# A change to a kernel

A Trainium2 kernel in Tile for eight cores. Each change is traced through the code before it is run; then its result is given, and at the end why.

## The inputs

From the reference program:

~~~python
kernel_name = 'mk_adj_resnorm_d1_adj_r2_6542ea'
_drawn_inputs = setup_float32
def setup_float32(seed: int=0):
    np.random.seed(seed)
    _w = jnp.asarray
    def _rec_inputs():
        import jax
        import jax.numpy as jnp
        _gk = jax.random.key(0)
        x = -8.776e-05 + 1 * jax.random.normal(jax.random.fold_in(_gk, 1), (10000, 128), jnp.float32)
        _a = jax.random.bernoulli(jax.random.fold_in(_gk, 2), 0.0002, (10000, 10000))
        _a = jnp.logical_or(_a, jnp.eye(10000, dtype=bool))
        _af = _a.astype(jnp.float32)
        _af = _af * jax.random.uniform(jax.random.fold_in(_gk, 3), (10000, 10000), jnp.float32, 0.05, 1)
        adj = _af
        return (x, adj)
    x, adj = _rec_inputs()
    def _L0_gnn_setup():
        import jax, jax.numpy as jnp
        import numpy as np
        N_USER = 10000
        N_ITEM = 10000
        HID = 128
        key = jax.random.key(0)
        k1, k2, k3, k4, k5, k6, k7 = jax.random.split(key, 7)
        scale = 1.0 / np.sqrt(HID)
        return {'user_feat': jax.random.normal(k1, (N_USER, HID), dtype=jnp.float32), 'item_feat': jax.random.normal(k2, (N_ITEM, HID), dtype=jnp.float32), 'adj': jax.random.uniform(k3, (N_USER, N_ITEM), dtype=jnp.float32), 'W_item': jax.random.uniform(k4, (HID, HID), dtype=jnp.float32, minval=-scale, maxval=scale), 'b_item': jax.random.uniform(k5, (HID,), dtype=jnp.float32, minval=-scale, maxval=scale), 'W_user': jax.random.uniform(k6, (HID, HID), dtype=jnp.float32, minval=-scale, maxval=scale), 'b_user': jax.random.uniform(k7, (HID,), dtype=jnp.float32, minval=-scale, maxval=scale)}
    _L0_gnn_all = _L0_gnn_setup()
    _L0_gnn_in = {k: v for k, v in _L0_gnn_all.items() if k in ('item_feat', 'W_item', 'b_item', 'W_user', 'b_user')}
    del _L0_gnn_all
    return {'x': x, 'adj': adj, 'L0_gnn_item_feat': _L0_gnn_in['item_feat'], 'L0_gnn_W_item': _L0_gnn_in['W_item'], 'L0_gnn_b_item': _L0_gnn_in['b_item'], 'L0_gnn_W_user': _L0_gnn_in['W_user'], 'L0_gnn_b_user': _L0_gnn_in['b_user']}
def setup_float32(seed=0):
    import zlib
    import numpy as np
    out = dict(_drawn_inputs(seed))
    spreads = {}
    factors = {}
    for name, (base, spread) in spreads.items():
        noise = np.random.default_rng([zlib.crc32(name.encode()), seed]).standard_normal(out[name].shape)
        drawn = base * np.exp(spread * noise) if base else spread * noise
        out[name] = jnp.asarray(drawn.astype(out[name].dtype))
    for name, factor in factors.items():
        out[name] = (out[name] * factor).astype(out[name].dtype)
    return out
def setup_inputs():
    return {k: jnp.asarray(v).astype(jnp.bfloat16) for k, v in setup_float32(0).items()}
~~~

## The kernel

This version passes the check below.

~~~python
import concourse.bass as bass
import concourse.tile as tile
from concourse import mybir
from concourse.masks import make_identity
from concourse.replica_groups import get_cc_xor_peer_info
BF = mybir.dt.bfloat16
F32 = mybir.dt.float32
U32 = mybir.dt.uint32
ALU = mybir.AluOpType
ACTF = mybir.ActivationFunctionType
ENG = mybir.EngineType
NC = 10
PW = 127
P0 = 1000 - 7 * PW
NQ = 1250
NB = 20
JF = NQ // 64
W = NB * 64
EPS = 1e-5
PIECES = [(0, 3), (3, 6), (6, 8), (8, 10)]
SWAPS = [(0, 2), (2, 4), (4, 6), (6, 8), (8, 10)]
ORDER = [(t[0], int(t[1])) for t in "s0 s1 s2 o0 s3 o1 s4 o2 s5 o3 s6 o4 s7 o5 s8 o6 s9 o7 o8 o9".split()]
GROUPS = {0: [("s", 0, 4)], 2: [("o", 0, 4)], 5: [("s", 4, 8)], 10: [("o", 4, 8)], 13: [("s", 8, 10)]}
LATE = ("o", 8, 10)
CUTS = {18: (0, 10, 20), 19: (0, 10, 20)}
def input_shard_spec():
    return {"adj": (None, "hbm"), "L0_gnn_item_feat": ("hbm", None)}
def kernel(tc, ins, outs):
    nc = tc.nc
    item = ins["L0_gnn_item_feat"]
    adj = ins["adj"].rearrange("(P c) f -> P c f", c=NC)
    x = ins["x"].rearrange("(P c) d -> P (c d)", c=NC)
    out = outs[0].rearrange("(P c) d -> P c d", c=NC)
    with (
        tc.sbuf_pool(name="const", bufs=1) as cpool,
        tc.sbuf_pool(name="trp", bufs=4) as tpool,
        tc.sbuf_pool(name="work", bufs=2) as wpool,
        tc.psum_pool(name="acc", bufs=3) as accp,
        tc.psum_pool(name="pst", bufs=2) as pst,
    ):
        w_it = cpool.tile([128, 128], BF, name="w_it")
        w_us = cpool.tile([128, 128], BF, name="w_us")
        b_it = cpool.tile([128, 128], BF, name="b_it")
        b_row = cpool.tile([1, 128], BF, name="b_row")
        b_us = cpool.tile([1, 128], BF, name="b_us")
        ring = cpool.tile([128, 8, 3 * W], BF, name="ring")
        bbuf = {t: [cpool.tile([128, 4, W], BF, name=f"bbuf_{t}{i}") for i in range(2)] for t in "so"}
        it = ring[:, 6:8, :].rearrange("p k f -> p (k f)")[:, 0 : NB * 256].rearrange("p (j d) -> p j d", d=256)
        nc.vector.memset(it[:, JF, :], 0.0)
        nc.vector.memset(bbuf["s"][0][:].bitcast(U32), 0)
        nc.scalar.dma_start(out=w_it[:], in_=ins["L0_gnn_W_item"][:, :])
        for j0, j1 in ((0, 8), (8, JF)):
            for q in range(4):
                src = item[q * NQ + 64 * j0 : q * NQ + 64 * j1, :].rearrange("(j c b) d -> c j (b d)", c=32, b=2)
                nc.sync.dma_start(out=it[32 * q : 32 * q + 32, j0:j1, :], in_=src)
        rest = (NQ - 64 * JF) // 2
        for q in range(4):
            src = item[q * NQ + 64 * JF : (q + 1) * NQ, :].rearrange("(c b) d -> c (b d)", b=2)
            nc.gpsimd.dma_start(out=it[32 * q : 32 * q + rest, JF, :], in_=src)
        nc.gpsimd.dma_start(out=b_row[:], in_=ins["L0_gnn_b_item"].rearrange("(o d) -> o d", o=1))
        pid = nc.partition_id()
        place_o = (pid + 7) % 8
        place_s = (pid + 8 - (pid % 2) * 2) % 8
        base = {"o": place_o * PW, "s": place_s * PW}
        high = {"o": (place_o % 7) * PW + P0, "s": (place_s % 7) * PW + P0}
        full = {"o": pid != 0, "s": pid != 1}
        is0 = pid == 0
        ident = cpool.tile([128, 128], BF, name="ident")
        make_identity(nc, ident[:])
        ones = cpool.tile([1, 128], BF, name="ones")
        nc.gpsimd.memset(ones[:], 1.0)
        eps = cpool.tile([128, 1], F32, name="eps")
        nc.gpsimd.memset(eps[:], EPS)
        xs = cpool.tile([128, NC, 128], BF, name="xs")
        nc.gpsimd.memset(xs[96:128, :, :], 0.0)
        xf = xs[:].rearrange("p c d -> p (c d)")
        nc.gpsimd.dma_start(out=w_us[:], in_=ins["L0_gnn_W_user"][:, :])
        nc.gpsimd.dma_start(out=b_us[:], in_=ins["L0_gnn_b_user"].rearrange("(o d) -> o d", o=1))
        nc.gpsimd.dma_start(out=xf[0:P0, :], in_=x[bass.ds(base["o"], P0), :])
        nc.gpsimd.dma_start(out=xf[P0:PW, :], in_=x[bass.ds(high["o"], PW - P0), :], cond=full["o"])
        def cuts(k):
            c = CUTS.get(k, (0, NB))
            return list(zip(c, c[1:]))
        def place(k, j0, j1):
            return ring[:, k % 8, 192 * j0 : 192 * j1].rearrange("p (g f) -> p g f", g=3)
        for k in range(6):
            nc.gpsimd.memset(place(k, 0, NB)[:, :, NQ:], 0.0)
        for t, i in (("o", 0), ("s", 1), ("o", 1)):
            nc.gpsimd.memset(bbuf[t][i][:].bitcast(U32), 0)
        where = {}
        def load_b(t, c0, c1, eng=nc.sync, after=None):
            i = sum(1 for key in where if key[0] == t and key[1] in starts[t]) % 2
            for c in range(c0, c1):
                where[t, c] = bbuf[t][i][:, c - c0, :]
            for q in range(4):
                for r0, r1, b, kw in ((0, P0 - 96, base[t] + 96, {}), (P0 - 96, PW - 96, high[t], {"cond": full[t]})):
                    d = eng.dma_start(out=bbuf[t][i][32 * q + r0 : 32 * q + r1, 0 : c1 - c0, 0:NQ],
                                      in_=adj[bass.ds(b, r1 - r0), c0:c1, q * NQ : (q + 1) * NQ], **kw)
                    if after is not None:
                        tc.add_manual_dep(d.ins, after.ins.name,
                                          mybir.DependencyInfo(mybir.DependencyClass.Sync, mybir.DependencyReason.DATA),
                                          reason="not before its time")
        starts = {t: {c0 for g in [*GROUPS.values(), [LATE]] for u, c0, _ in g if u == t} for t in "so"}
        def load(k):
            if k >= len(ORDER):
                return
            for g in GROUPS.get(k, ()):
                load_b(*g)
            t, c = ORDER[k]
            for j0, j1 in cuts(k):
                dst = place(k, j0, j1)
                f0, f1 = 64 * j0, min(64 * j1, NQ)
                if j0 and j1 == NB:
                    nc.gpsimd.memset(dst[:, :, f1 - f0 :], 0.0)
                for q in range(4):
                    src = adj[bass.ds(base[t], 96), c, q * NQ + f0 : q * NQ + f1].rearrange("(g r) f -> r g f", r=32)
                    nc.sync.dma_start(out=dst[32 * q : 32 * q + 32, :, 0 : f1 - f0], in_=src)
        def transpose_to(dst, srcs):
            ps = pst.tile([128, 1024], BF, name="ps_t")
            for i, s in enumerate(srcs):
                nc.tensor.transpose(ps[:, 128 * i : 128 * i + 128], s, ident[:])
            nc.scalar.copy(dst, ps[:, : 128 * len(srcs)])
        wT = cpool.tile([128, 256], BF, name="wT")
        h = cpool.tile([128, 2 * NB, 128], BF, name="h")
        xT = cpool.tile([128, NC, 128], BF, name="xT")
        res = cpool.tile([128, NC, 128], BF, name="res")
        mine = cpool.tile([128, NC, 128], BF, name="mine")
        theirs = cpool.tile([128, NC, 128], BF, name="theirs")
        every = cpool.tile([128, 7, NC, 128], BF, name="every")
        with tc.collective(replica_groups=[list(range(8))], shared_outs=[theirs[:], every[:]],
                           sems=len(SWAPS) + len(PIECES)) as cc:
            itv = it.rearrange("p j (b d) -> p (j b) d", b=2)
            def make_h():
                transpose_to(wT[:, 0:128], [w_it[:]])
                ps = pst.tile([128, 512], F32, name="ps_h")
                nc.tensor.matmul(ps[:, 0:128], ones[:], b_row[:], start=True, stop=True)
                nc.scalar.copy(b_it[:], ps[:, 0:128])
                held = []
                for k in range(0, 2 * NB + 8, 8):
                    if k < 2 * NB:
                        itT = wpool.tile([128, 1024], BF, name="itT")
                        transpose_to(itT[:], [itv[:, k + i, :] for i in range(8)])
                        held.append((k, itT))
                    if k == 0:
                        continue
                    k0, it0 = held.pop(0)
                    for m in range(0, 8, 4):
                        ps = pst.tile([128, 512], F32, name="ps_h")
                        for i in range(4):
                            nc.tensor.matmul(ps[:, 128 * i : 128 * (i + 1)], it0[:, 128 * (m + i) : 128 * (m + i + 1)],
                                             wT[:, 0:128], start=True, stop=True)
                        nc.vector.tensor_tensor(h[:, k0 + m : k0 + m + 4, :], ps[:].rearrange("p (a d) -> p a d", d=128),
                                                b_it[:].unsqueeze(1).to_broadcast([128, 4, 128]), op=ALU.add)
                for k in (6, 7):
                    nc.gpsimd.memset(place(k, 0, NB)[:, :, NQ:], 0.0)
            def make_xT():
                transpose_to(wT[:, 128:256], [w_us[:]])
                for c0, c1 in ((0, 5), (5, 10)):
                    transpose_to(xT[:, c0:c1, :].rearrange("p a d -> p (a d)"), [xs[:, c, :] for c in range(c0, c1)])
            hv = h[:].rearrange("p (j b) d -> p j b d", b=2)
            def swap(si):
                c0, c1 = SWAPS[si]
                sem = cc.sems[si]
                for arm in tc.SwitchCoreId([ENG.Pool], n=128):
                    peer = get_cc_xor_peer_info(arm.logical, 1)
                    cc.remote_dma(theirs[:, c0:c1, :], mine[:, c0:c1, :], remote_sem=sem,
                                  pid=peer.peer_pid, routing_id=peer.peer_routing_id,
                                  dma_engine_mask=peer.peer_dma_mask)
                    cc.wait_inc(sem, bin(peer.peer_dma_mask).count("1"), acquire=[theirs[:, c0:c1, :]])
            def send(pi):
                c0, c1 = PIECES[pi]
                sem = cc.sems[len(SWAPS) + pi]
                for arm in tc.SwitchCoreId([ENG.Pool], n=128):
                    rank = arm.logical % 8
                    if rank:
                        peer = get_cc_xor_peer_info(arm.logical, rank)
                        cc.remote_dma(every[:, rank - 1, c0:c1, :], res[:, c0:c1, :], remote_sem=sem,
                                      pid=peer.peer_pid, routing_id=peer.peer_routing_id,
                                      dma_engine_mask=peer.peer_dma_mask)
                    else:
                        got = sum(bin(get_cc_xor_peer_info(arm.logical + r, r).peer_dma_mask).count("1")
                                  for r in range(1, 8))
                        cc.wait_inc(sem, got, acquire=[every[:, :, c0:c1, :]])
            def store(pi):
                c0, c1 = PIECES[pi]
                last = pi == len(PIECES) - 1
                nc.sync.dma_start(out=out[0 : 7 * PW, c0:c1, :].rearrange("(r p) c d -> p r (c d)", p=PW),
                                  in_=every[0:PW, :, c0:c1, :].rearrange("p r c d -> p r (c d)"), cond=is0)
                (nc.scalar if last else nc.sync).dma_start(out=out[7 * PW : 1000, c0:c1, :], in_=res[0:P0, c0:c1, :], cond=is0)
            def finish_steps(ci, acc):
                last = ci == NC - 1
                y = wpool.tile([128, 128], F32, name="y")
                st = wpool.tile([128, 6], F32, name="st")
                mv = wpool.tile([128, 2], F32, name="mv")
                rstd = wpool.tile([128, 2], F32, name="rstd")
                yield nc.vector.scalar_tensor_tensor(y[:], acc[:, 0:128], 0.0, xs[:, ci, :], op0=ALU.max, op1=ALU.add)
                yield nc.vector.bn_stats(st[:], y[:])
                nc.vector.bn_aggr(mv[:], st[:])
                nc.scalar.activation(rstd[:, 0:1], mv[:, 1:2], ACTF.Sqrt, bias=eps[:], scale=1.0)
                yield mv
                nc.vector.reciprocal(rstd[:, 0:1], rstd[:, 0:1])
                if last:
                    nc.vector.tensor_scalar(res[:, ci, :], y[:], mv[:, 0:1], rstd[:, 0:1],
                                            op0=ALU.subtract, op1=ALU.mult)
                else:
                    nc.vector.scalar_tensor_tensor(rstd[:, 1:2], mv[:, 0:1], -1.0, rstd[:, 0:1],
                                                   op0=ALU.mult, op1=ALU.mult)
                    nc.scalar.activation(res[:, ci, :], y[:], ACTF.Identity, bias=rstd[:, 1:2], scale=rstd[:, 0:1])
                for pi, (_, c1) in enumerate(PIECES):
                    if c1 == ci + 1:
                        send(pi)
                        stores.append([pi, 3])
            lns, stores = [], []
            def ln(i=len(ORDER) * 2, late=False):
                if lns and (lns[0][1] < i or lns[0][1] == i and late) and next(lns[0][0], None) is None:
                    lns.pop(0)
            parts = [(k, j0, j1) for k in range(len(ORDER)) for j0, j1 in cuts(k)]
            ts = []
            def flip_b(i):
                lead = 1 if parts[i][0] < 18 <= parts[min(i + 2, len(parts) - 1)][0] else 2
                while len(ts) < min(i + 1 + lead, len(parts)):
                    k, j0, j1 = parts[len(ts)]
                    t = tpool.tile([128, NB, 4, 32], U32, name="t")
                    ts.append(t)
                    a = where[ORDER[k]][:, 64 * j0 : 64 * j1].bitcast(U32)
                    nc.vector.transpose(t[:, 0 : j1 - j0, 3, :], a.rearrange("p (j c) -> p j c", c=32))
            def flip_a(t, k, j0, j1):
                return nc.vector.transpose(t[:, 0 : j1 - j0, 0:3, :].rearrange("p j g r -> p g j r"),
                                    place(k, j0, j1).bitcast(U32).rearrange("p g (j c) -> p g j c", c=32))
            with tc.manual_schedule(engines={ENG.DVE, ENG.PE, ENG.SP}):
                make_h()
                load(0)
                load(1)
                flip_b(-1)
                for i, (k, j0, j1) in enumerate(parts):
                    kind, c = ORDER[k]
                    if j0 == 0:
                        load(k + 2)
                        if k == 2:
                            make_xT()
                        acc = accp.tile([128, 512], F32, name="acc")
                        if kind == "o":
                            nc.tensor.matmul(acc[:, 0:128], ones[:], b_us[:], start=True, stop=False)
                            nc.tensor.matmul(acc[:, 0:128], xT[:, c, :], wT[:, 128:256], start=False, stop=False)
                    for e in stores:
                        e[1] -= 1
                    while stores and stores[0][1] < 0:
                        store(stores.pop(0)[0])
                    if kind == "o" and j1 == NB:
                        nc.tensor.matmul(acc[:, 0:128], ident[:], theirs[:, c, :], start=False, stop=False)
                    t = ts[i]
                    done = flip_a(t, k, j0, j1)
                    if k == 13:
                        load_b(*LATE, eng=nc.gpsimd, after=done)
                    if i < len(parts) - 1:
                        ln(i)
                    flip_b(i)
                    if i < len(parts) - 1:
                        ln(i, True)
                    tv = t[:].rearrange("p j g r -> p j (g r)").bitcast(BF).rearrange("p j (u b) -> p j u b", b=2)
                    for j in range(j0, j1):
                        for b in range(2):
                            nc.tensor.matmul(acc[:, 0:128], tv[:, j - j0, :, b], hv[:, j, b, :],
                                             start=(kind == "s" and j == 0 and b == 0), stop=(j == NB - 1 and b == 1))
                    if j1 == NB and kind == "o":
                        lns.append((finish_steps(c, acc), i + 1))
                    elif j1 == NB:
                        nc.scalar.copy(mine[:, c, :], acc[:, 0:128])
                        for si, (_, c1) in enumerate(SWAPS):
                            if c1 == c + 1:
                                swap(si)
                while lns:
                    ln()
                for pi, _ in stores:
                    store(pi)
~~~

## The check

Each version is built for the chip and then run in the instruction-level simulator with its race detector on. The run must end, and the outputs must be finite and agree with the reference within bounds. A version can fail by a data race, a semaphore race, a deadlock, NaN or inf, wrong values, a read of memory that it has not written, or a refusal by the build. The simulator fills memory that was never written with NaN and refuses most reads of bytes that still belong to an earlier tile. Tile gives a tile its slot at its first write; tiles of one tag take their slots in the order in which the code first writes them, while other ready work may be reordered; a deadlock over slots is found when the kernel is built.

## Change 1, to the kernel above

~~~diff
--- before.py
+++ after.py
@@ -14,15 +14,17 @@
 P0 = 1000 - 7 * PW
 NQ = 1250
 NB = 20
-JF = NQ // 64
+JH = NB // 2
 W = NB * 64
+LEFT = NQ - 32 * 2 * JH
+VALID = [(0, JH, 32), (JH, JH + LEFT % (2 * JH) // 2, LEFT // (2 * JH) + 1), (JH + LEFT % (2 * JH) // 2, NB, LEFT // (2 * JH))]
 EPS = 1e-5
 PIECES = [(0, 3), (3, 6), (6, 8), (8, 10)]
-SWAPS = [(0, 2), (2, 4), (4, 6), (6, 8), (8, 10)]
-ORDER = [(t[0], int(t[1])) for t in "s0 s1 s2 o0 s3 o1 s4 o2 s5 o3 s6 o4 s7 o5 s8 o6 s9 o7 o8 o9".split()]
-GROUPS = {0: [("s", 0, 4)], 2: [("o", 0, 4)], 5: [("s", 4, 8)], 10: [("o", 4, 8)], 13: [("s", 8, 10)]}
-LATE = ("o", 8, 10)
-CUTS = {18: (0, 10, 20), 19: (0, 10, 20)}
+SWAPS = [(0, 2), (2, 4), (4, 6), (6, 8), (9, 10), (8, 9)]
+ORDER = [(t[0], int(t[1])) for t in "s0 s1 s2 o0 s3 o1 s4 o2 s5 o3 s6 o4 s7 o5 s9 o6 s8 o9 o7 o8".split()]
+GROUPS = {0: [("s", 0, 4)], 2: [("o", 0, 4)], 5: [("s", 5, 9)], 10: [("o", 5, 9)]}
+ON_PE = (4, 9)
+CUTS = {18: (0, JH, NB), 19: (0, JH, NB)}
 def input_shard_spec():
     return {"adj": (None, "hbm"), "L0_gnn_item_feat": ("hbm", None)}
 def kernel(tc, ins, outs):
@@ -36,27 +38,32 @@
         tc.sbuf_pool(name="trp", bufs=4) as tpool,
         tc.sbuf_pool(name="work", bufs=2) as wpool,
         tc.psum_pool(name="acc", bufs=3) as accp,
-        tc.psum_pool(name="pst", bufs=2) as pst,
+        tc.psum_pool(name="pst", bufs=3) as pst,
+        tc.psum_pool(name="psh", bufs=2) as psh,
     ):
         w_it = cpool.tile([128, 128], BF, name="w_it")
         w_us = cpool.tile([128, 128], BF, name="w_us")
         b_it = cpool.tile([128, 128], BF, name="b_it")
+        b_part = [cpool.tile([128, 128], BF, name=f"b_part{i}") for i in range(2)]
+        mask = cpool.tile([128, 2], F32, name="mask")
         b_row = cpool.tile([1, 128], BF, name="b_row")
         b_us = cpool.tile([1, 128], BF, name="b_us")
         ring = cpool.tile([128, 8, 3 * W], BF, name="ring")
         bbuf = {t: [cpool.tile([128, 4, W], BF, name=f"bbuf_{t}{i}") for i in range(2)] for t in "so"}
         it = ring[:, 6:8, :].rearrange("p k f -> p (k f)")[:, 0 : NB * 256].rearrange("p (j d) -> p j d", d=256)
-        nc.vector.memset(it[:, JF, :], 0.0)
+        nc.vector.memset(it[:, JH:NB, :].bitcast(U32), 0)
         nc.vector.memset(bbuf["s"][0][:].bitcast(U32), 0)
         nc.scalar.dma_start(out=w_it[:], in_=ins["L0_gnn_W_item"][:, :])
-        for j0, j1 in ((0, 8), (8, JF)):
+        for i, nc_ in ((0, 32), (1, LEFT // (2 * JH))):
             for q in range(4):
-                src = item[q * NQ + 64 * j0 : q * NQ + 64 * j1, :].rearrange("(j c b) d -> c j (b d)", c=32, b=2)
-                nc.sync.dma_start(out=it[32 * q : 32 * q + 32, j0:j1, :], in_=src)
-        rest = (NQ - 64 * JF) // 2
+                i0 = q * NQ + i * 64 * JH
+                src = item[i0 : i0 + nc_ * 2 * JH, :].rearrange("(c i) d -> c (i d)", c=nc_)
+                nc.sync.dma_start(out=it[32 * q : 32 * q + nc_, JH * i : JH * (i + 1), :].rearrange("p j f -> p (j f)"), in_=src)
+        rest = LEFT % (2 * JH)
         for q in range(4):
-            src = item[q * NQ + 64 * JF : (q + 1) * NQ, :].rearrange("(c b) d -> c (b d)", b=2)
-            nc.gpsimd.dma_start(out=it[32 * q : 32 * q + rest, JF, :], in_=src)
+            src = item[(q + 1) * NQ - rest : (q + 1) * NQ, :].rearrange("(o i) d -> o (i d)", o=1)
+            p = 32 * q + LEFT // (2 * JH)
+            nc.gpsimd.dma_start(out=it[p : p + 1, JH : JH + rest // 2, :].rearrange("p j f -> p (j f)"), in_=src)
         nc.gpsimd.dma_start(out=b_row[:], in_=ins["L0_gnn_b_item"].rearrange("(o d) -> o d", o=1))
         pid = nc.partition_id()
         place_o = (pid + 7) % 8
@@ -85,33 +92,39 @@
             return ring[:, k % 8, 192 * j0 : 192 * j1].rearrange("p (g f) -> p g f", g=3)
         for k in range(6):
             nc.gpsimd.memset(place(k, 0, NB)[:, :, NQ:], 0.0)
+        nc.gpsimd.memset(place(7, 0, NB)[:, 1:, NQ:], 0.0)
         for t, i in (("o", 0), ("s", 1), ("o", 1)):
             nc.gpsimd.memset(bbuf[t][i][:].bitcast(U32), 0)
         where = {}
-        def load_b(t, c0, c1, eng=nc.sync, after=None):
+        def load_b(t, c0, c1):
             i = sum(1 for key in where if key[0] == t and key[1] in starts[t]) % 2
             for c in range(c0, c1):
                 where[t, c] = bbuf[t][i][:, c - c0, :]
             for q in range(4):
                 for r0, r1, b, kw in ((0, P0 - 96, base[t] + 96, {}), (P0 - 96, PW - 96, high[t], {"cond": full[t]})):
-                    d = eng.dma_start(out=bbuf[t][i][32 * q + r0 : 32 * q + r1, 0 : c1 - c0, 0:NQ],
+                    nc.sync.dma_start(out=bbuf[t][i][32 * q + r0 : 32 * q + r1, 0 : c1 - c0, 0:NQ],
                                       in_=adj[bass.ds(b, r1 - r0), c0:c1, q * NQ : (q + 1) * NQ], **kw)
-                    if after is not None:
-                        tc.add_manual_dep(d.ins, after.ins.name,
-                                          mybir.DependencyInfo(mybir.DependencyClass.Sync, mybir.DependencyReason.DATA),
-                                          reason="not before its time")
-        starts = {t: {c0 for g in [*GROUPS.values(), [LATE]] for u, c0, _ in g if u == t} for t in "so"}
+        def rows(t):
+            return bbuf[t][0][:].rearrange("p k f -> p (k f)").rearrange("p (h q f) -> p h q f", h=2, q=4)
+        def load_rows(t, c):
+            for i in range(2):
+                f0, f1 = 64 * JH * i, min(64 * JH * (i + 1), NQ)
+                for r0, r1, b, kw in ((0, P0, base[t], {}), (P0, PW, high[t], {"cond": full[t]})):
+                    src = adj[bass.ds(b, r1 - r0), c, :].rearrange("p (q f) -> p q f", q=4)[:, :, f0:f1]
+                    nc.sync.dma_start(out=rows(t)[r0:r1, i, :, 0 : f1 - f0], in_=src, **kw)
+        starts = {t: {c0 for g in GROUPS.values() for u, c0, _ in g if u == t} for t in "so"}
         def load(k):
             if k >= len(ORDER):
                 return
             for g in GROUPS.get(k, ()):
                 load_b(*g)
             t, c = ORDER[k]
+            if c in ON_PE:
+                load_rows(t, c)
+                return
             for j0, j1 in cuts(k):
                 dst = place(k, j0, j1)
                 f0, f1 = 64 * j0, min(64 * j1, NQ)
-                if j0 and j1 == NB:
-                    nc.gpsimd.memset(dst[:, :, f1 - f0 :], 0.0)
                 for q in range(4):
                     src = adj[bass.ds(base[t], 96), c, q * NQ + f0 : q * NQ + f1].rearrange("(g r) f -> r g f", r=32)
                     nc.sync.dma_start(out=dst[32 * q : 32 * q + 32, :, 0 : f1 - f0], in_=src)
@@ -132,27 +145,35 @@
             itv = it.rearrange("p j (b d) -> p (j b) d", b=2)
             def make_h():
                 transpose_to(wT[:, 0:128], [w_it[:]])
-                ps = pst.tile([128, 512], F32, name="ps_h")
+                ps = psh.tile([128, 512], F32, name="ps_h")
                 nc.tensor.matmul(ps[:, 0:128], ones[:], b_row[:], start=True, stop=True)
                 nc.scalar.copy(b_it[:], ps[:, 0:128])
+                biases = [b_it]
+                for m, (_, _, n) in enumerate(VALID[1:]):
+                    nc.vector.tensor_reduce(mask[:, m : m + 1], ident[:].rearrange("p (q c) -> p q c", c=32)[:, :, 0:n],
+                                            axis=mybir.AxisListType.XY, op=ALU.add)
+                    nc.vector.tensor_scalar(b_part[m][:], b_it[:], mask[:, m : m + 1], None, op0=ALU.mult)
+                    biases.append(b_part[m])
                 held = []
                 for k in range(0, 2 * NB + 8, 8):
                     if k < 2 * NB:
-                        itT = wpool.tile([128, 1024], BF, name="itT")
+                        itT = wpool.tile([128, 1024], BF, name="itT", bufs=3)
                         transpose_to(itT[:], [itv[:, k + i, :] for i in range(8)])
                         held.append((k, itT))
                     if k == 0:
                         continue
                     k0, it0 = held.pop(0)
                     for m in range(0, 8, 4):
-                        ps = pst.tile([128, 512], F32, name="ps_h")
+                        ps = psh.tile([128, 512], F32, name="ps_h")
                         for i in range(4):
                             nc.tensor.matmul(ps[:, 128 * i : 128 * (i + 1)], it0[:, 128 * (m + i) : 128 * (m + i + 1)],
                                              wT[:, 0:128], start=True, stop=True)
-                        nc.vector.tensor_tensor(h[:, k0 + m : k0 + m + 4, :], ps[:].rearrange("p (a d) -> p a d", d=128),
-                                                b_it[:].unsqueeze(1).to_broadcast([128, 4, 128]), op=ALU.add)
-                for k in (6, 7):
-                    nc.gpsimd.memset(place(k, 0, NB)[:, :, NQ:], 0.0)
+                        pv = ps[:].rearrange("p (a d) -> p a d", d=128)
+                        for (v0, v1, _), bias in zip(VALID, biases):
+                            a0, a1 = max(2 * v0, k0 + m), min(2 * v1, k0 + m + 4)
+                            if a0 < a1:
+                                nc.vector.tensor_tensor(h[:, a0:a1, :], pv[:, a0 - k0 - m : a1 - k0 - m, :],
+                                                        bias[:].unsqueeze(1).to_broadcast([128, a1 - a0, 128]), op=ALU.add)
             def make_xT():
                 transpose_to(wT[:, 128:256], [w_us[:]])
                 for c0, c1 in ((0, 5), (5, 10)):
@@ -188,7 +209,7 @@
                                   in_=every[0:PW, :, c0:c1, :].rearrange("p r c d -> p r (c d)"), cond=is0)
                 (nc.scalar if last else nc.sync).dma_start(out=out[7 * PW : 1000, c0:c1, :], in_=res[0:P0, c0:c1, :], cond=is0)
             def finish_steps(ci, acc):
-                last = ci == NC - 1
+                last = ci == ORDER[-1][1]
                 y = wpool.tile([128, 128], F32, name="y")
                 st = wpool.tile([128, 6], F32, name="st")
                 mv = wpool.tile([128, 2], F32, name="mv")
@@ -206,11 +227,14 @@
                     nc.vector.scalar_tensor_tensor(rstd[:, 1:2], mv[:, 0:1], -1.0, rstd[:, 0:1],
                                                    op0=ALU.mult, op1=ALU.mult)
                     nc.scalar.activation(res[:, ci, :], y[:], ACTF.Identity, bias=rstd[:, 1:2], scale=rstd[:, 0:1])
-                for pi, (_, c1) in enumerate(PIECES):
-                    if c1 == ci + 1:
-                        send(pi)
-                        stores.append([pi, 3])
+                for pi in whole(PIECES, "done", ci):
+                    send(pi)
+                    stores.append([pi, 3])
             lns, stores = [], []
+            ready = {"done": set(), "s": set()}
+            def whole(groups, kind, c):
+                ready[kind].add(c)
+                return [i for i, (c0, c1) in enumerate(groups) if c0 <= c < c1 and ready[kind] >= set(range(c0, c1))]
             def ln(i=len(ORDER) * 2, late=False):
                 if lns and (lns[0][1] < i or lns[0][1] == i and late) and next(lns[0][0], None) is None:
                     lns.pop(0)
@@ -220,13 +244,17 @@
                 lead = 1 if parts[i][0] < 18 <= parts[min(i + 2, len(parts) - 1)][0] else 2
                 while len(ts) < min(i + 1 + lead, len(parts)):
                     k, j0, j1 = parts[len(ts)]
+                    if ORDER[k][1] in ON_PE:
+                        ts.append(None)
+                        continue
                     t = tpool.tile([128, NB, 4, 32], U32, name="t")
                     ts.append(t)
                     a = where[ORDER[k]][:, 64 * j0 : 64 * j1].bitcast(U32)
-                    nc.vector.transpose(t[:, 0 : j1 - j0, 3, :], a.rearrange("p (j c) -> p j c", c=32))
+                    nc.vector.transpose(t[:, 0 : j1 - j0, 3, :].rearrange("p (h j) r -> p h j r", j=JH),
+                                        a.rearrange("p (h c j) -> p h j c", c=32, j=JH))
             def flip_a(t, k, j0, j1):
-                return nc.vector.transpose(t[:, 0 : j1 - j0, 0:3, :].rearrange("p j g r -> p g j r"),
-                                    place(k, j0, j1).bitcast(U32).rearrange("p g (j c) -> p g j c", c=32))
+                return nc.vector.transpose(t[:, 0 : j1 - j0, 0:3, :].rearrange("p (h j) g r -> p g h j r", j=JH),
+                                           place(k, j0, j1).bitcast(U32).rearrange("p g (h c j) -> p g h j c", c=32, j=JH))
             with tc.manual_schedule(engines={ENG.DVE, ENG.PE, ENG.SP}):
                 make_h()
                 load(0)
@@ -249,26 +277,39 @@
                     if kind == "o" and j1 == NB:
                         nc.tensor.matmul(acc[:, 0:128], ident[:], theirs[:, c, :], start=False, stop=False)
                     t = ts[i]
-                    done = flip_a(t, k, j0, j1)
-                    if k == 13:
-                        load_b(*LATE, eng=nc.gpsimd, after=done)
+                    if t is not None:
+                        flip_a(t, k, j0, j1)
                     if i < len(parts) - 1:
                         ln(i)
                     flip_b(i)
                     if i < len(parts) - 1:
                         ln(i, True)
-                    tv = t[:].rearrange("p j g r -> p j (g r)").bitcast(BF).rearrange("p j (u b) -> p j u b", b=2)
-                    for j in range(j0, j1):
-                        for b in range(2):
-                            nc.tensor.matmul(acc[:, 0:128], tv[:, j - j0, :, b], hv[:, j, b, :],
-                                             start=(kind == "s" and j == 0 and b == 0), stop=(j == NB - 1 and b == 1))
+                    blocks = [(j, b) for j in range(j0, j1) for b in range(2)]
+                    def multiply(lhsT, j, b):
+                        nc.tensor.matmul(acc[:, 0:128], lhsT, hv[:, j, b, :], start=(kind == "s" and j == 0 and b == 0),
+                                         stop=(j == NB - 1 and b == 1))
+                    if t is not None:
+                        tv = t[:].rearrange("p j g r -> p j (g r)").bitcast(BF).rearrange("p j (u b) -> p j u b", b=2)
+                        for j, b in blocks:
+                            multiply(tv[:, j - j0, :, b], j, b)
+                    else:
+                        rv = rows(kind).rearrange("p h q (c j b) -> p h j b (q c)", c=32, b=2)
+                        held = []
+                        for g in range(0, len(blocks) + 16, 8):
+                            if g < len(blocks):
+                                itT = wpool.tile([128, 1024], BF, name="itT", bufs=3)
+                                transpose_to(itT[:], [rv[:, j // JH, j % JH, b] for j, b in blocks[g : g + 8]])
+                                held.append(itT)
+                            if g >= 16:
+                                itT = held.pop(0)
+                                for m, (j, b) in enumerate(blocks[g - 16 : g - 8]):
+                                    multiply(itT[:, 128 * m : 128 * m + 128], j, b)
                     if j1 == NB and kind == "o":
                         lns.append((finish_steps(c, acc), i + 1))
                     elif j1 == NB:
                         nc.scalar.copy(mine[:, c, :], acc[:, 0:128])
-                        for si, (_, c1) in enumerate(SWAPS):
-                            if c1 == c + 1:
-                                swap(si)
+                        for si in whole(SWAPS, "s", c):
+                            swap(si)
                 while lns:
                     ln()
                 for pi, _ in stores:
~~~

### Trace

1. Hunks in order.
- Constants: JF goes; JH=10, LEFT and VALID arrive; SWAPS has 6 entries; ORDER ends s9 o6 s8 o9 o7 o8; groups become (5,9); ON_PE=(4,9); LATE goes.
- Pools and tiles: `pst` gets 3 bufs, a new `psh` gets 2; `b_part`, `mask` are added.
- Item loading into `it` is relaid; the memset covers j 10..19.
- Slot 7 gets an early pad memset for g≥1.
- `load_b` loses `eng`/`after`; `rows` and `load_rows` reuse `bbuf[t][0]`; the cut pad memset goes.
- `make_h` masks the bias; `itT` gets bufs=3; memsets of slots 6 and 7 go.
- `last`, `whole` and `ready` change the triggers.
- Flips use a new column order; columns 4 and 9 are transposed on TensorE.

2. Constants. LEFT = 1250-640 = 610; 610%20 = 10. VALID = (0,10,32), (10,15,31), (15,20,30). Item i of a quarter maps to half h, c, jj, b by i = 640h+20c+2jj+b. The last item, 1249, is offset 609 in half 1: c=30, jj=4, b=1, so j=14 holds c≤30 and j=15 holds c≤29. The table agrees.

3. Item load. For i=0, `nc_`=32, src is [32, 2560], out is 10*256 = 2560 wide. For i=1, 30 rows of 2560 starting at item 640. The rest is items 1240..1249, [1, 1280], into partition 32q+30, `it[p, 10:15]` = 1280. No quarter overlaps another. Are all bytes of `it` written? Half 0 fills 32 partitions for four q; half 1 has the memset `it[:, JH:NB, :].bitcast(U32)`, tracked before the DMAs. Yes.

4. Column order in the flips. `a.rearrange("p (h c j) -> p h j c", c=32, j=JH)`: u32 index 320h+10c+j, column 640h+20c+2j+b. That is the item map of step 2. For a cut, 320 words give h=1. In `flip_a` the pattern has partition plus g,h,j,c. Is that too many dims? The Trainium skill's SBUF page describes an operand as a start address with step/count pairs in a 4-D layout and a separate channel count, so four free dims have room. The input also merges (g,h): g steps 640 words, h steps 320. The output merges (h,j) into one dim of step 128. Shapes (3,2,10,32) match.

5. Pads, since three memsets went. The multiply now relies on h being zero there.
- Cut k=18, second half: `dst` pad 610..639 of g=0 is ring element 2530..2559, the old g=1 zero pad; g=1 is 3170..3199, old column data from s6; g=2 is 3810..3839, an old pad. All finite and written. Slot 3 (k=3, then k=19) is the same.
- Slot 7, g=0 pad 1250..1279 lies inside `it` (slot 7 elements 0..1279): item values or memset zeros, finite. Pads of g=1,2 come from `place(7, 0, NB)[:, 1:, NQ:]`, outside `it`.
- Slot 6: k=6 is s4 and k=14 is s9, both in ON_PE, so slot 6 is never a ring place.
Finite times zero is zero, provided h is zero.

6. Is h zero at pads? `it` is 0 there, so the product is 0, and the bias must be masked. `mask` sums ident over q and c<n: 1 where p%32<n, for n=31 and 30. F32 output and bf16 input; `mask[:, m : m + 1]` is an fp32 pointer scalar. Chunks: k0+m=28 splits at 30 into (28,30) with `b_part[0]` and (30,32) with `b_part[1]`; the psum slices are 0:2 and 2:4. First chunk 0..4 uses `b_it`. Last 36..40 uses `b_part[1]`. Zero at c=30, j≥15 and c=31. Closed.

7. `bbuf` reuse. rows view: 4*1280 = 5120 = 2*4*640. Load of s4 is `load(6)` at k=4; by then `flip_b(3)` has extended `ts` to 6 entries, parts 0..5, so s3 (k=4) has been read in the traced order. o4 loads at k=9; `flip_b(8)` reached part 10, and o3 is k=9. s9 loads at k=12 after s4's transposes at k=6; o9 at k=15 after o4 at k=11. The index `i` in `load_b`: starts are {0,5}, so group 5 lands in buffer 1 for s (k=3) and o (k=8), and buffer 0 stays for rows. Column 8 is in group (5,9). Every order is one that Tile derives from writes traced after reads.

8. Unwritten bytes in rows? Half 1 columns 610..639, partition 127, and rows 111..126 on a core with false cond hold older group data or zeros from the full memsets. Columns 610..639 meet zero h; the extra rows only give output rows that `store` omits (`every[0:PW]`, `res[0:P0]`).

9. TensorE path. `rv` = "p h j b (q c)": q steps 640, c steps 20, 32*20 = 640, so (q c) merges into 128 with step 20. Output partition 32q+c, column row: as lhsT it contracts with `hv[:, j, b, :]`. g=0: T0; g=8: T1; g=16: T2, multiply blocks 0..7; g=24: T3 takes T0's slot, whose reads were issued at g=16; g=32: T4, blocks 16..23; g=40: 24..31; g=48: 32..39. Five tiles in, five out, and each slot's reads are issued before the next tile takes it, so three `itT` slots cannot deadlock. `ps_t` with 3 slots waits only on ScalarE copies, which wait on earlier TensorE reads. start on j=0,b=0 for s only; stop at j=19,b=1.

10. PSUM. acc 3 + ps_t 3 + ps_h 2 = 8 banks, each tile 2 KiB: exactly the eight there are. Transposes clear accumulation bits of their own bank, per the Trainium skill's PSUM page; acc sits in others, so the open group survives interleaving. SBUF grows by about 2.5 KiB, with `ring` 60, `bbuf` 40, `t` 40 KiB as the main parts; the total, about 190 KiB, stays under 208.

11. Skipped parts. `ts.append(None)` keeps indices; `t is not None` guards `flip_a`. `where` is not asked for columns 4 or 9. Leads at i=16,17 are 1 and `tpool` has four slots with fewer live than before.

12. Triggers. s order 0..7, 9, 8: `whole` fires swaps 0..3, then index 4 (9,10) at k=14, index 5 at k=16. o9 reads `theirs[:, 9]` at k=17, o8 at k=19. Done order 0..6, 9, 7, 8 fires pieces 0,1,2,3 once each; piece 3 at ci=8, which is `ORDER[-1][1]`. `sems` = 6+4 = 10, indices disjoint. `whole` is defined before any generator runs.

13. acc slots at the end: s8, o9, o7 take three; o8 takes s8's, freed by the copy to `mine`. o9's finish starts at part 18 late; o7's at part 20. No wait on later work.

14. Weighing. No fault followed through. The riskiest new access is the read of stale pad columns against h, closed by the masked `b_part` bias over zeroed `it`. Left open: acceptance of the per-tile `bufs=3`, the XY reduction and the four-free-dim transpose by the builder. The forecast is a pass.

Verdict before the run: it passes the check (chance of passing: 82 in 100).

### Result

The version passed the check.

## Why change 1 passed

A near version read memory that it had not written, or went out of bounds:

~~~text
concourse.bass_interp.WorkerFailure: Worker process crashed during simulation: 1 (exit code 1), 2 (exit code 1), 3 (exit code 1), 4 (exit code 1), 5 (exit code 1), 6 (exit code 1), 7 (exit code 1)
Worker 1 raised RuntimeError: Attempt to read data for sbuf tensor ring_120 (id: 14) accessed memory that's partially uninitialized
(The other workers' errors are in this exception's `raised`, and on stderr.)
~~~

From that version to this one:

~~~diff
--- before.py
+++ after.py
@@ -93,4 +93,5 @@
         for k in range(6):
             nc.gpsimd.memset(place(k, 0, NB)[:, :, NQ:], 0.0)
+        nc.gpsimd.memset(place(7, 0, NB)[:, 1:, NQ:], 0.0)
         for t, i in (("o", 0), ("s", 1), ("o", 1)):
             nc.gpsimd.memset(bbuf[t][i][:].bitcast(U32), 0)
~~~

The likeliest break was the padding of ring slot 7. Before the change, `make_h` cleared it with `for k in (6, 7):` after `it` had been consumed; the change removes that loop. Yet `flip_a` still reads all 1280 elements of each group in `place(k, j0, j1)`, while the load writes only 1250.

Slot 7 serves k=7 (o2) and k=15 (o6). Its elements 0..1279 lie under `it`, j 15..19, which `nc.vector.memset(it[:, JH:NB, :].bitcast(U32), 0)` and the item loads write. Elements 2530..2559 and 3810..3839, the pads of groups 1 and 2, lie outside `it`. Only `nc.gpsimd.memset(place(7, 0, NB)[:, 1:, NQ:], 0.0)` writes them before k=7. Slot 6 needs nothing: k=6 and k=14 are s4 and s9, both in `ON_PE`.

The near version lacks just that memset, and its run stopped with `ring_120` "partially uninitialized". The reader is likely `flip_a` at k=7; the message does not name it. The deciding rule, that a version can fail by a read of memory that it has not written, comes from the check and that message.

Group 0's pad may keep nonzero item values because h is zero there: `it` is zero and the bias is masked by `b_part`. That is read from the code.

The trace in hindsight. Step 5 decided it: it found that slot 7's group 0 pad lies inside `it`, that groups 1 and 2 need the new memset, and that slot 6 is never a ring place. Step 6 supplied the other half, zero h rows at the padded columns. The counts recomputed (pad offsets 2530, 3170 and 3810, eight banks, five `itT` tiles, ten semaphores) agree with the code. The pass settles the doubts left in step 14: the builder accepts the per-tile `bufs=3`, the XY reduction and the transpose patterns of `flip_a`. It settles nothing about a chip; that is not run.

To carry over. When a change drops a memset of padding that a full-width transpose still reads, list for each slot which earlier write covers each group's pad, and check that whatever stale value remains is multiplied by a true zero.
